# A change to a kernel

A Trainium2 kernel in Tile. Each change is traced through the code before it is run; then its result is given, and at the end why.

## The inputs

From the reference program:

~~~python
kernel_name = 'mk_adj_resnorm_d4_adj_64_5ce835'
~~~

The reference program's inputs, by name, type and shape:

~~~text
x: float32 [3327, 64]
adj: float32 [3327, 3327]
L0_gnn_t: float32 [1]
L1_gnn_att_W: float32 [128, 1]
L1_gnn_att_b: float32 [1]
L2_gnn_W: float32 [2, 128, 64]
L3_gnn_weight: float32 [64, 64]
L3_gnn_bias: float32 [64]
~~~

## The kernel

This version passes the check below. Parts that the changes do not touch are left out, as marked.

~~~python
from contextlib import ExitStack
import numpy as np
import concourse.bass as bass
import concourse.tile as tile
from concourse import mybir
from concourse.masks import make_identity
from concourse._compat import with_exitstack
F32 = mybir.dt.float32
BF16 = mybir.dt.bfloat16
I16 = mybir.dt.int16
I32 = mybir.dt.int32
AF = mybir.ActivationFunctionType
ALU = mybir.AluOpType
AX = mybir.AxisListType
PSUM = bass.MemoryType.PSUM
P = 128
N = 3327
NB = 26
NP = NB * P
D = 64
CW = 416
HALF = NP // 2
NBH = NB // 2
def slot(jb):
    return 2 * (jb % NBH) + jb // NBH
CPH = HALF // CW
QW = NP // 4
CPQ = QW // CW
EARLY = 4
LATE = 2
UNDER_WAY = 4
LN_EPS = 1e-5
MIN_NORM = 1e-15
ATANH_MAX = float(np.float32(1.0 - 1e-7))
MAX_NORM = 1.0 - 0.004
MIN_DIST2 = 1e-7
MAX_EXP = 43.0
NEAR = 63.0
CUBIC_LEAD = -0.4082944518361063
CUBIC_ROOT = -1.39229596292
CUBIC_SHIFT = 0.0453813261445
CUBIC_REST = 1.75705840270866
NEIGH = 100
GROUP = 3
LEAD = 3
STEP = float(2**7)
@with_exitstack
def kernel_body(
    ctx: ExitStack,
    tc: tile.TileContext,
    x_in: bass.AP,
# ... lines 52 to 58 left out
):
    nc = tc.nc
    const = ctx.enter_context(tc.tile_pool(name="const", bufs=1))
    small = ctx.enter_context(tc.tile_pool(name="small", bufs=2))
    xpool = ctx.enter_context(tc.tile_pool(name="xpool", bufs=2))
    early = ctx.enter_context(tc.tile_pool(name="early", bufs=1))
    x0 = xpool.tile([P, NB, D], F32, tag="x", name="x0")
    for h in range(2):
        nc.sync.dma_start(
            x0[:, h::2, :], x_in[h * HALF : (h + 1) * HALF].rearrange("(c p) d -> p c d", p=P)
        )
    ident = const.tile([P, P], F32, name="ident")
    make_identity(nc, ident)
    attw_sb = const.tile([D, 2], F32, name="attw_sb")
    w2_dg = const.tile([P, 4, P], F32, name="w2_dg")
    w3_dg = const.tile([P, P], F32, name="w3_dg")
    b3_sb = const.tile([P, 1], F32, name="b3_sb")
    nc.vector.memset(w2_dg, 0.0)
    nc.vector.memset(w3_dg, 0.0)
    nc.vector.memset(b3_sb, 0.0)
    attb_sb = const.tile([P, 1], F32, name="attb_sb")
    with nc.allow_non_contiguous_dma(reason="two short columns"):
        nc.scalar.dma_start(attw_sb, att_w.rearrange("(t d) o -> d (t o)", d=D))
        for h in range(2):
            rows = slice(h * D, (h + 1) * D)
            nc.scalar.dma_start(
                w2_dg[rows, :, rows], w2.rearrange("k (t p) d -> p (k t) d", p=D)
            )
            nc.scalar.dma_start(w3_dg[rows, rows], w3)
        nc.scalar.dma_start(b3_sb[:D, :], b3.rearrange("(d o) -> d o", o=1))
    nc.scalar.dma_start(attb_sb, att_b.partition_broadcast(P))
    wl_neg = const.tile([D, P], F32, name="wl_neg")
    nc.vector.memset(wl_neg, -1.0)
    nc.vector.tensor_scalar(wl_neg, wl_neg, attw_sb[:, 0:1], None, ALU.mult)
    attw_dg = const.tile([P, 4], F32, name="attw_dg")
    w_last = const.tile([P, 4], F32, name="w_last")
    nc.vector.memset(attw_dg, 0.0)
    nc.vector.memset(w_last, 0.0)
    with nc.allow_non_contiguous_dma(reason="short columns"):
        for h in range(2):
            rows, two = slice(h * D, (h + 1) * D), slice(2 * h, 2 * h + 2)
            nc.scalar.dma_start(
                attw_dg[rows, two], att_w.rearrange("(t d) o -> d (t o)", d=D)
# ... lines 102 to 107 left out
    ones = const.tile([P, 1], F32, name="ones")
    nc.vector.memset(ones, 1.0)
    real = const.tile([P, NB], F32, name="real")
# ... lines 111 to 115 left out
    tri_f = const.tile([P, P], F32, name="tri_f")
# ... lines 117 to 125 left out
    tri = const.tile([P, P], BF16, name="tri")
    nc.vector.tensor_copy(tri, tri_f)
    rest = const.tile([P, P], BF16, name="rest")
    nc.vector.tensor_scalar(rest, tri_f, -1.0, -STEP, ALU.mult, ALU.add)
    center = const.tile([P, P], F32, name="center")
    nc.vector.memset(center, 0.0)
    for h in range(2):
        rows = slice(h * D, (h + 1) * D)
        nc.vector.memset(center[rows, rows], -1.0 / D)
    nc.vector.tensor_tensor(center, center, ident, ALU.add)
    center2 = const.tile([P, D], F32, name="center2")
    nc.vector.tensor_tensor(center2, center[:, :D], center[:, D:], ALU.add)
    nc.vector.tensor_scalar(w3_dg, w3_dg, float(2**27), None, ALU.mult)
    all_m = const.tile([P, P], F32, name="all_m")
    nc.vector.tensor_copy(all_m, ident)
    for h in range(2):
        rows, last = slice(h * D, (h + 1) * D), slice((h + 1) * D - 1, (h + 1) * D)
        nc.vector.tensor_scalar(all_m[rows, last], ident[rows, last], -1.0, None, ALU.add)
    def block(pool, jb, **kw):
        at = pool.tile([P, NP], F32, **kw)
        nc.sync.dma_start(at, adjT[jb * P : (jb + 1) * P, :])
        return at
    kept = {jb: block(early, jb, name=f"kept_{jb}") for jb in range(NB - EARLY, NB)}
    def bc(v, width=D):
        return v.unsqueeze(2).to_broadcast([P, NB, width])
    def stat(tag):
        return small.tile([P, NB], F32, tag=tag, name=tag)
    def dot(nat, a, b, tag):
        prod = nat.tile([P, NB, D], F32, tag="prod", name=f"prod_{tag}")
        if a is b:
            nc.scalar.activation(prod, a, AF.Square)
        else:
            nc.vector.tensor_tensor(prod, a, b, ALU.mult)
        r = stat(tag)
        nc.vector.tensor_reduce(r, prod, axis=AX.X, op=ALU.add)
        return r
    last_sqrt = [None]
    def rsqrt(v, tag, w=NB):
        r0 = stat(f"{tag}_r0")[:, :w]
        last_sqrt[0] = nc.scalar.activation(r0, v, AF.Sqrt)
        nc.vector.reciprocal(r0, r0)
        t = stat(f"{tag}_t")[:, :w]
        nc.vector.tensor_tensor(t, v, r0, ALU.mult)
        nc.vector.tensor_tensor(t, t, r0, ALU.mult)
        nc.vector.tensor_scalar(t, t, -0.5, 1.5, ALU.mult, ALU.add)
        r = stat(f"{tag}_r")[:, :w]
        nc.vector.tensor_tensor(r, r0, t, ALU.mult)
        return r
    def layernorm(nat, h, xn):
        mean = stat("ln_mean")
        nc.vector.tensor_reduce(mean, h, axis=AX.X, op=ALU.add)
        nc.vector.tensor_scalar(mean, mean, 1.0 / D, None, ALU.mult)
        nc.vector.tensor_tensor(h, h, bc(mean), ALU.subtract)
        var = dot(nat, h, h, "ln_var")
        nc.vector.tensor_scalar(var, var, 1.0 / D, LN_EPS, ALU.mult, ALU.add)
        nc.vector.tensor_tensor(xn, h, bc(rsqrt(var, "ln")), ALU.mult)
    def to_columns(ps, src, width, dst, name):
        for g in range(0, NB, 4):
            n = min(4, NB - g)
            pt = ps.tile([P, 4 * P], F32, tag="pt", name=f"pt_{name}_{g}")
            for c in range(n):
                nc.tensor.transpose(pt[:width, c * P : (c + 1) * P], src[:, slot(g + c), :], ident)
            copy = nc.vector.tensor_copy if (g // 4) % 2 else nc.scalar.copy
            copy(dst[:width, g * P : (g + n) * P], pt[:width, : n * P])
    def by_half(v):
        return v.rearrange("p (n h) d -> p n h d", h=2)
    def stack_columns(ps, src, dst, name):
        pairs = by_half(src)
        for g in range(0, NBH, 4):
            n = min(4, NBH - g)
            pt = ps.tile([P, 4 * P], F32, tag="pt", name=f"pt_{name}_{g}")
            for c in range(n):
                nc.tensor.transpose(
                    pt[:, c * P : (c + 1) * P],
                    pairs[:, g + c].rearrange("p h d -> p (h d)"),
                    ident,
                )
            copy = nc.vector.tensor_copy if (g // 4) % 2 else nc.scalar.copy
            copy(dst[:, g * P : (g + n) * P], pt[:, : n * P])
    def unstack_rows(ps, src, name):
        for g in range(0, NBH, 4):
            n = min(4, NBH - g)
            pt = ps.tile([P, 4, 2, D], F32, tag="pr", name=f"pr_{name}_{g}")
            for c in range(n):
                nc.tensor.transpose(
                    pt[:, c].rearrange("p h d -> p (h d)"),
                    src[:, (g + c) * P : (g + c + 1) * P],
                    ident,
                )
            yield g, n, pt[:, :n]
    def add_halves(acc, w, at, start, stop):
        for c in range(CPH):
            for h in range(2):
                o = h * HALF + c * CW
                nc.tensor.matmul(
                    acc[c][h * D : (h + 1) * D, :], w, at[:, o : o + CW], start=start, stop=stop
                )
    def to_rows(ps, src, width, name):
        per = 512 // width
        for g, n in ((0, 7), (7, 6), (13, 7), (20, 6)):
            pt = ps.tile([P, per, width], F32, tag="pr", name=f"pr_{name}_{g}")
            for c in range(n):
                nc.tensor.transpose(
                    pt[:, c, :], src[:width, (g + c) * P : (g + c + 1) * P], ident[:width, :width]
                )
            yield g, n, pt[:, :n, :]
    @with_exitstack
    def layers(ctx, x2, kept, ready, ahead_ctx, strm):
        nat = ctx.enter_context(tc.tile_pool(name="nat", bufs=1))
        cols = ctx.enter_context(tc.tile_pool(name="cols", bufs=2))
        l3m = ctx.enter_context(tc.tile_pool(name="l3m", bufs=4))
        in_order = ctx.enter_context(ExitStack())
        in_order.enter_context(tc.manual_schedule(engines={mybir.EngineType.PE}))
        groups = [(g, min(4, NBH - g)) for g in range(0, NBH, 4)]
        def to_stack(ps, src, dst, g, n, copy, name):
            pt = ps.tile([P, 4 * P], F32, tag="pt", name=f"pt_{name}_{g}")
            for c in range(n):
                nc.tensor.transpose(
                    pt[:, c * P : (c + 1) * P],
                    by_half(src)[:, g + c].rearrange("p h d -> p (h d)"), ident,
                )
            copy(dst[:, g * P : (g + n) * P], pt[:, : n * P])
        def node_products(ps, hT, w, g, n, name):
            pt = ps.tile([P, 4, 2, D], F32, tag="pn", name=f"pn_{name}_{g}")
            for c in range(n):
                nc.tensor.matmul(
                    pt[:, c].rearrange("p h d -> p (h d)"),
                    hT[:, (g + c) * P : (g + c + 1) * P], w, start=True, stop=True,
                )
            return pt[:, :n]
        x3 = xpool.tile([P, NB, D], F32, tag="x", name="x3")
        hT = cols.tile([P, HALF], F32, tag="hT", name="hT_0")
        with tc.tile_pool(name="l2p", bufs=2, space=PSUM) as l2p, tc.tile_pool(
            name="l2a", bufs=CPH, space=PSUM
        ) as l2a:
            for g, n in groups:
                to_stack(l2p, x2, hT, g, n, nc.scalar.copy, "x2")
            for k in range(2):
                hw = nat.tile([P, NB, D], F32, tag="hw", name=f"hw_{k}")
                nxt = cols.tile([P, HALF], F32, tag="hT", name=f"hT_{k + 1}")
                acc = [l2a.tile([P, CW], F32, tag="acc", name=f"acc2_{k}_{c}") for c in range(CPH)]
                for c, (g, n) in enumerate(groups):
                    pn = node_products(l2p, hT, w2_dg[:, 2 * k, :], g, n, f"l2_{k}")
                    nc.vector.tensor_copy(by_half(hw)[:, g : g + n], pn)
                    nc.tensor.matmul(
                        acc[c], w2_dg[:, 2 * k + 1, :], hT[:, c * CW : (c + 1) * CW],
                        start=True, stop=False,
                    )
                warm = small.tile([P, 1], F32, tag="warm", name=f"warm_{k}")
                nc.scalar.activation(warm, ones, AF.Tanh)
                def add(c, jb, at, last):
                    for h in range(2):
                        o = h * HALF + c * CW
                        nc.tensor.matmul(
                            acc[c][h * D : (h + 1) * D, :], hw[:, slot(jb), :], at[:, o : o + CW],
                            start=False, stop=last,
                        )
                stay = list(kept)
                others = [jb for jb in range(NB) if jb not in kept and jb not in ready]
                share = -(-len(others) // (len(stay) - 2))
                order = list(ready)
                for i, jb in enumerate(stay[:-2]):
                    order += [jb] + others[i * share : (i + 1) * share]
                seen = {}
                for jb in order:
                    at = ready.get(jb, kept.get(jb))
                    if at is None:
                        at = seen[jb] = block(strm, jb, tag="at", name=f"at_l2_{k}_{jb}")
                    for c in range(CPH):
                        add(c, jb, at, False)
                for c in range(CPH):
                    for jb in stay[-2:]:
                        add(c, jb, kept[jb], jb == stay[-1])
                    nc.scalar.activation(nxt[:, c * CW : (c + 1) * CW], acc[c], AF.Tanh)
                ready = {jb: seen[jb] for jb in list(seen)[-UNDER_WAY:]}
                hT = nxt
        ahead_ctx.close()
        l3n = ctx.enter_context(tc.tile_pool(name="l3n", bufs=1, reuse_waits="tile"))
        hid = l3n.tile([P, NB, D], F32, name="hid")
        sq = l3n.tile([P, NB, D], F32, name="sq")
        var = stat("l_var")
        xT = cols.tile([P, HALF], F32, tag="hT", name="xT_3")
        s12 = l3n.tile([P, NB, 2, D], BF16, name="s12")
        s3 = l3n.tile([P, NB, D], BF16, name="s3")
        l3w = ctx.enter_context(tc.tile_pool(name="l3w", bufs=2, reuse_waits="tile"))
        l3c = ctx.enter_context(
            tc.tile_pool(name="l3c", bufs=1, space=PSUM, reuse_waits="tile")
        )
        cnt = [l3c.tile([P, 2, 512], F32, name=f"cnt_{c}")[:, :, :CW] for c in range(2)]
        steps = [(h, jb) for h in range(2) for jb in range(NB - 1, -1, -1)]
        mask, ws = {}, {}
        def masks(q):
            if q >= len(steps):
                return
            h, jb = steps[q]
            half = slice(h * HALF, (h + 1) * HALF)
            if jb in kept and jb >= NB - EARLY:
                at = kept[jb][:, half]
            else:
                at = l3w.tile([P, HALF], F32, tag="ah", bufs=4, name=f"ah_{h}_{jb}")
                nc.sync.dma_start(at, adjT[jb * P : (jb + 1) * P, half])
            mask[q] = l3m.tile([P, HALF], BF16, tag="mask", name=f"mask_{h}_{jb}")
            nc.vector.tensor_scalar(mask[q], at, 0.0, None, ALU.not_equal)
        def count(c, mat, q, start):
            for e in range(2):
                of = slice((2 * c + e) * CW, (2 * c + e + 1) * CW)
                nc.tensor.matmul(
                    cnt[c][:, e, :], mat, mask[q][:, of], start=start,
                    stop=(mat is tri), skip_group_check=True,
                )
        def read(q):
            if q >= len(steps):
                return
            h, jb = steps[q]
            for c in range(2):
                w = l3w.tile(
                    [P, 2, CW], BF16, tag=f"w{c}", bufs=LEAD + GROUP + 2, name=f"w_{h}_{jb}_{c}"
                )
                if c:
                    nc.vector.tensor_scalar(w.bitcast(I16), cnt[c], 0.0, None, ALU.max)
                else:
                    nc.scalar.activation(w.bitcast(I16), cnt[c], AF.Relu)
                ws[q, c] = w
        def advance(c, q):
            if q + 1 >= len(steps):
                return
            first = steps[q + 1][1] == NB - 1
            if not first:
                count(c, rest, q, False)
            count(c, tri, q + 1, first)
        def rsqrt_of(v, w):
            nc.vector.tensor_scalar(v, v, 1.0 / D, LN_EPS, ALU.mult, ALU.add)
            return rsqrt(v, "ln", w)
        def spread(v, n):
            return v.unsqueeze(2).to_broadcast([P, n, D])
        masks(0)
        masks(1)
        with tc.tile_pool(name="l3t", bufs=1, space=PSUM, reuse_waits="tile") as l3t:
            for g, n in groups:
                pr = l3t.tile([P, 4, 2, D], F32, tag="pr", bufs=2, name=f"pr_h2_{g}")
                for c in range(n):
                    nc.tensor.matmul(
                        pr[:, c].rearrange("p h d -> p (h d)"),
                        hT[:, (g + c) * P : (g + c + 1) * P], center, start=True, stop=True,
                    )
                sl = slice(2 * g, 2 * (g + n))
                nc.vector.tensor_tensor(
                    hid[:, sl], pr[:, :n].rearrange("p n h d -> p (n h) d"), x2[:, sl], ALU.add
                )
                nc.scalar.activation(sq[:, sl], hid[:, sl], AF.Square)
                nc.vector.tensor_reduce(var[:, sl], sq[:, sl], axis=AX.X, op=ALU.add)
            for part in (groups[:2], groups[2:]):
                sl = slice(2 * part[0][0], 2 * (part[-1][0] + part[-1][1]))
                w = sl.stop - sl.start
                r = rsqrt_of(var[:, sl], w)
                for g, n in part:
                    s = slice(2 * g, 2 * (g + n))
                    o = s.start - sl.start
                    nc.vector.tensor_tensor(
                        x3[:, s], hid[:, s], spread(r[:, o : o + 2 * n], 2 * n), ALU.mult
                    )
            for c in range(2):
                count(c, tri, 0, True)
            for q in range(LEAD):
                read(q)
                masks(q + 2)
                for c in range(2):
                    advance(c, q)
            rr = nat.tile([P, NB, D], F32, tag="hw", name="rr")
            for i, (g, n) in enumerate(groups):
                copy = nc.vector.tensor_copy if i % 2 else nc.scalar.copy
                to_stack(l3t, x3, xT, g, n, copy, "x3")
                pn = node_products(l3t, xT, w3_dg, g, n, "l3").rearrange("p n h d -> p (n h) d")
                sl = slice(2 * g, 2 * (g + n))
                nc.scalar.copy(s12[:, sl, 0, :], pn)
                nc.vector.tensor_tensor(rr[:, sl], pn, s12[:, sl, 0, :], ALU.subtract)
                nc.scalar.copy(s12[:, sl, 1, :], rr[:, sl])
                nc.gpsimd.tensor_tensor(s3[:, sl], rr[:, sl], s12[:, sl, 1, :], ALU.subtract)
        l3a = ctx.enter_context(
            tc.tile_pool(name="l3a", bufs=2, space=PSUM, reuse_waits="tile")
        )
        x4 = xpool.tile([P, NB, D], F32, tag="x", name="x4")
        acc, later = {}, []
        def acc_tile(name):
            return l3a.tile([P, 2, 512], F32, tag="acc", name=name)
        def products(q, c):
            h, jb = steps[q]
            first, last = jb == NB - 1, jb == 0
            if first:
                acc[h, c] = acc_tile(f"acc3_{h}_{c}")[:, :, :CW]
            def high(q, c):
                for e in range(2):
                    nc.tensor.matmul(
                        acc[h, c][:, e, :], s12[:, slot(jb)].rearrange("p t d -> p (t d)"),
                        ws[q, c][:, e, :], start=first, stop=last,
                    )
            later.append((q, c))
            if not last:
                high(q, c)
            if c and (len(later) == 2 * GROUP or last):
                for ql, cl in later:
                    for e in range(2):
                        nc.tensor.matmul(
                            acc[h, cl][e * D : (e + 1) * D, e, :], s3[:, slot(steps[ql][1]), :],
                            ws[ql, cl][:, e, :], start=False, stop=False,
                        )
                later.clear()
                if last:
                    high(q, 0)
                    high(q, 1)
        def sums_out(h):
            accT = cols.tile([P, HALF], F32, tag="hT", name=f"accT_{h}")
            to = [
                accT[:, 2 * c * CW : 2 * (c + 1) * CW].rearrange("p (e k) -> p e k", e=2)
                for c in range(2)
            ]
            nc.scalar.activation(to[0], acc[h, 0], AF.Identity, bias=b3_sb)
            nc.vector.tensor_scalar(to[1], acc[h, 1], b3_sb, None, ALU.add)
            return accT
        def half_out(h, accT):
            pr = acc_tile(f"pr_o_{h}").rearrange("p e k -> p (e k)")[:, : NBH * D]
            pr = pr.rearrange("p (n d) -> p n d", d=D)
            xh, hh, sh = (by_half(t)[:, :, h] for t in (x3, hid, sq))
            for b in range(NBH):
                nc.tensor.matmul(
                    pr[:, b, :], accT[:, b * P : (b + 1) * P], center2, start=True, stop=True
                )
            v = small.tile([P, NBH], F32, tag="v_out", name=f"v_out_{h}")
            for s in (slice(0, 8), slice(8, NBH)):
                nc.vector.tensor_tensor(hh[:, s], pr[:, s], xh[:, s], ALU.add)
                nc.scalar.activation(sh[:, s], hh[:, s], AF.Square)
                nc.vector.tensor_reduce(v[:, s], sh[:, s], axis=AX.X, op=ALU.add)
            r = rsqrt_of(v, NBH)
            xo = by_half(x4)[:, :, h]
            for s in (slice(0, 8), slice(8, NBH)):
                nc.vector.tensor_tensor(xo[:, s], hh[:, s], spread(r[:, s], s.stop - s.start), ALU.mult)
                o = h * HALF
                last = min(s.stop, (N - o) // P)
                nc.sync.dma_start(
                    out[o + s.start * P : o + last * P].rearrange("(c p) d -> p c d", p=P),
                    xo[:, s.start : last],
                )
                if last < s.stop:
                    nc.sync.dma_start(out[o + last * P :], xo[: N - o - last * P, last])
        accT = None
        for q in range(LEAD, len(steps) + LEAD + 1):
            read(q)
            masks(q + 2)
            p = q - LEAD if q < NB + LEAD else q - LEAD - 1
            for c in range(2):
                if q < len(steps):
                    advance(c, q)
                if q != NB + LEAD:
                    products(p, c)
            if q == NB + LEAD - 1:
                accT = sums_out(0)
            if q == NB + LEAD:
                half_out(0, accT)
        half_out(1, sums_out(1))
    x1 = xpool.tile([P, NB, D], F32, tag="x", name="x1")
    with tc.tile_pool(name="l0", bufs=1) as l0:
        hid = l0.tile([P, NB, D], F32, name="hid0")
        nc.vector.tensor_scalar(hid, x0, 0.9, None, ALU.mult)
        layernorm(l0, hid, x1)
    with tc.tile_pool(name="l1", bufs=1) as l1:
        aa = l1.tile([P, NB], F32, name="aa")
        g1 = l1.tile([P, NB], F32, name="g1")
        ga = l1.tile([P, NB], F32, name="ga")
        xn2 = l1.tile([P, NB], F32, name="xn2")
        xn = l1.tile([P, NB], F32, name="xn")
        rxn = l1.tile([P, NB], F32, name="rxn")
        gs = l1.tile([P, NB], F32, name="gs")
        gs2 = l1.tile([P, NB], F32, name="gs2")
        gk = l1.tile([P, NB], F32, name="gk")
        lpn = l1.tile([P, NB], F32, name="lpn")
        flag = l1.tile([1, 1], I32, name="flag")
        with tc.tile_pool(name="l1a", bufs=1) as l1a, tc.tile_pool(
            name="l1ap", bufs=1, space=PSUM
        ) as l1ap:
            prod = l1a.tile([P, NB, D], F32, tag="prod", name="prod_a")
            nc.scalar.activation(prod, x1, AF.Square)
            nc.vector.tensor_reduce(aa, prod, axis=AX.X, op=ALU.add)
            low = stat("low")
            nc.vector.scalar_tensor_tensor(
                low, aa, NEAR, real, op0=ALU.is_lt, op1=ALU.mult
            )
            lows = small.tile([P, 1], F32, tag="lows", name="lows")
            nc.vector.tensor_reduce(lows, low, axis=AX.X, op=ALU.add)
            n_low = l1ap.tile([1, 1], F32, tag="low", name="n_low")
            nc.tensor.matmul(n_low, lows, ones, start=True, stop=True)
            nc.vector.tensor_copy(flag, n_low)
            nc.vector.tensor_scalar(g1, aa, -1.0, 1.0, ALU.mult, ALU.add)
# ... lines 518 to 520 left out
            nc.vector.tensor_scalar(gs, g1, MIN_NORM, -256.0, ALU.max, ALU.mult)
            n2 = stat("n2")
            nc.vector.tensor_scalar(n2, aa, MIN_DIST2, None, ALU.max)
            rn = rsqrt(n2, "pn")
            pn = stat("pn")
            nc.vector.tensor_tensor(pn, n2, rn, ALU.mult)
            nc.vector.tensor_scalar(pn, pn, ATANH_MAX, None, ALU.min)
            lm = stat("lm")
            with tc.issue_after(last_sqrt[0].ins):
                nc.scalar.activation(lpn, pn, AF.Ln, bias=1.0, scale=1.0)
                nc.scalar.activation(lm, pn, AF.Ln, bias=1.0, scale=-1.0)
            nc.vector.tensor_tensor(lpn, lpn, lm, ALU.subtract)
            nc.vector.tensor_tensor(lpn, lpn, rn, ALU.mult)
            nc.vector.tensor_scalar(lpn, lpn, 0.5, None, ALU.mult)
        def near_sphere(mT):
            with tc.tile_pool(name="n1", bufs=1) as n1:
                ljT = n1.tile([P, NP], F32, name="ljT")
                riT = n1.tile([P, HALF], F32, name="riT")
                lb = n1.tile([P, NP], F32, name="lb")
                xv = n1.tile([P, NB, D], F32, name="xv")
                rb = n1.tile([P, NB], F32, name="rb")
                dl = n1.tile([P, NB], F32, name="dl")
                al = n1.tile([P, NB], F32, name="al")
                with tc.tile_pool(name="n1a", bufs=1) as n1a, tc.tile_pool(
                    name="n1p", bufs=2, space=PSUM
                ) as n1p:
                    a3 = aa.unsqueeze(2)
                    nc.vector.reciprocal(ga, g1)
                    nc.vector.tensor_tensor(gk, gs, ga, ALU.mult)
                    nc.vector.tensor_tensor(gs2, gs, gs, ALU.mult)
                    g2 = stat("g2n")
                    nc.vector.tensor_scalar(g2, ga, -2.0, None, ALU.mult)
                    ri = n1a.tile([P, NB, D], F32, name="ri")
# ... lines 554 to 558 left out
                    lj = n1a.tile([P, NB, 2, D], F32, name="lj")
# ... lines 560 to 565 left out
                    for g in range(0, NB, 4):
                        n = min(4, NB - g)
                        pt = n1p.tile([P, 4 * P], F32, tag="pt", name=f"pt_lj_{g}")
                        for c in range(n):
                            nc.tensor.transpose(
                                pt[:, c * P : (c + 1) * P],
                                lj[:, slot(g + c)].rearrange("p e d -> p (e d)"),
# ... lines 573 to 576 left out
                    pr = n1p.tile([P, NBH, 2, 2], F32, tag="pr", bufs=1, name="pr")
# ... lines 578 to 590 left out
                    for g in range(0, NB, 4):
                        n = min(4, NB - g)
                        pl = n1p.tile([P, 4 * P], F32, tag="pl", name=f"pl_{g}")
# ... lines 594 to 614 left out
                TW = [P, 2, CW]
                with tc.tile_pool(name="n1w", bufs=2) as n1w, tc.tile_pool(
                    name="n1c", bufs=1, space=PSUM
                ) as n1c, tc.tile_pool(name="n1q", bufs=3, space=PSUM) as n1q:
                    def load(cp, jb):
                        at = n1w.tile([P, 2, 2 * CW], F32, tag="at", bufs=4, name=f"at1_{cp}_{jb}")
                        rows = adjT[jb * P : (jb + 1) * P, :].rearrange("p (h k) -> p h k", h=2)
                        nc.sync.dma_start(at, rows[:, :, cp * 2 * CW : (cp + 1) * 2 * CW])
                        return at
                    tiles = [(cp, jb, ci) for cp in range(2) for jb in range(NB) for ci in range(2)]
                    us, pqs, a_s, accs = {}, {}, {}, {}
                    def attention(pair):
# ... lines 627 to 630 left out
                        sg = n1w.tile([P, 2, 2 * CW], F32, tag="sg", name=f"sg_{pair}")
# ... lines 632 to 635 left out
                        for ci in range(2):
                            of = slice(ci * CW, (ci + 1) * CW)
                            u = n1w.tile(TW, F32, tag="u", bufs=4, name=f"u_{pair}_{ci}")
                            nc.gpsimd.tensor_tensor(u, sg[:, :, of], at[:, :, of], ALU.mult)
                            us[2 * pair + ci] = u
                    def products(t):
                        if t >= len(tiles):
                            return
                        cp, jb, ci = tiles[t]
                        c = 2 * cp + ci
                        pq = n1q.tile([P, 2, 512], F32, tag="pq", name=f"pq_{t}")[:, :, :CW]
                        for h in range(2):
                            rows = slice(h * D, (h + 1) * D)
                            nc.tensor.matmul(
                                pq[:, h, :], ljT[rows, jb * P : (jb + 1) * P],
                                riT[rows, c * CW : (c + 1) * CW], start=True, stop=True,
                            )
                        pqs[t] = pq
                    def linear(t):
                        if t >= len(tiles):
                            return
                        one = slice(slot(tiles[t][1]), slot(tiles[t][1]) + 1)
                        a_s[t] = n1w.tile(TW, F32, tag="a", bufs=3, name=f"a_{t}")
                        nc.vector.scalar_tensor_tensor(
                            a_s[t], pqs[t], dl[:, one], us.pop(t), op0=ALU.add, op1=ALU.mult
                        )
                        nc.scalar.activation(
                            pqs[t], pqs[t], AF.Square, bias=al[:, one], scale=ga[:, one]
                        )
                    def gather(t):
                        cp, jb, ci = tiles[t]
                        v = n1w.tile(TW, F32, tag="v", name=f"v_{t}")
# ... lines 668 to 671 left out
                        if jb == 0:
                            accs[cp, ci] = n1c.tile(
# ... lines 674 to 697 left out
        def near_end(mT, x2):
            with tc.tile_pool(name="l1e", bufs=1) as l1e, tc.tile_pool(
                name="l1m", bufs=4, space=PSUM
            ) as l1m, tc.tile_pool(name="l1t", bufs=1, space=PSUM) as l1t:
                groups = [(g, min(4, NBH - g)) for g in range(0, NBH, 4)]
                pms = []
                tt = l1t.tile([P, NBH, 2], F32, name="tt")
                prod = l1e.tile([P, NB, D], F32, name="prod_xm")
                sqm = l1e.tile([P, NB, D], F32, name="prod_mm")
                for g, n in groups:
                    pm = l1m.tile([P, 4, 2, D], F32, tag="pm", name=f"pm_{g}")
# ... lines 709 to 725 left out
                def st(tag):
                    return l1e.tile([P, NB], F32, name=f"e_{tag}")
                def of(op, a, b, tag):
                    r = st(tag)
                    vec(r, a, b, op)
                    return r
                def lin(a, scale, shift, tag, op=ALU.add):
                    r = st(tag)
                    sca(r, a, scale, shift, mul, op)
                    return r
# ... lines 736 to 771 left out
                def norm2(al, be, tag):
                    r = of(mul, al, p, f"{tag}_r")
                    bea = of(mul, be, aa, f"{tag}_b")
                    stt(r, r, 2.0, bea, op0=mul, op1=add)
                    vec(r, r, be, mul)
                    t = of(mul, al, al, f"{tag}_t")
                    vec(t, t, q, mul)
                    vec(r, r, t, add)
                    return r
# ... lines 781 to 792 left out
                bx = l1e.tile([P, NB, D], F32, name="bx")
                for (g, n), pm in zip(groups, pms):
                    sl = slice(2 * g, 2 * (g + n))
                    def one(v):
                        return v[:, sl].unsqueeze(2).to_broadcast([P, 2 * n, D])
# ... lines 798 to 800 left out
        def any_norm(m):
            with tc.tile_pool(name="g1", bufs=1) as gp:
                mT = gp.tile([D + 1, NP], F32, name="mTg")
                xv = gp.tile([P, NB, D + 1], F32, name="xvg")
                nrb = gp.tile([P, NB], F32, name="nrb")
                xrT = gp.tile([D + 2, NP], F32, name="xrT")
                xdT = gp.tile([D + 2, NP], F32, name="xdT")
                xeT = gp.tile([D + 2, NP], F32, name="xeT")
                lneg = gp.tile([P, NP], F32, name="lneg")
                a3 = aa.unsqueeze(2)
                with tc.tile_pool(name="g1a", bufs=1) as ga_, tc.tile_pool(
                    name="g1ap", bufs=2, space=PSUM
                ) as gap:
                    for k, (scale, dst) in enumerate(((1.0, xrT), (-2.0, xdT), (-2.0, xeT))):
                        aug = ga_.tile([P, NB, D + 2], F32, tag="aug", bufs=1, name=f"aug{k}")
# ... lines 816 to 822 left out
                    xtan = ga_.tile([P, NB, D], F32, name="xtan")
                    nc.vector.tensor_tensor(xtan, x1, bc(lpn), ALU.mult)
                    xtT = ga_.tile([D, NP], F32, name="xtT")
                    to_columns(gap, xtan, D, xtT, "xt")
                    for c in range(NP // CW):
                        pl = gap.tile([P, CW], F32, tag="pl", name=f"plg_{c}")
# ... lines 829 to 832 left out
                    pr = gap.tile([P, NB], F32, tag="prj", name="prj")
# ... lines 834 to 839 left out
                with tc.tile_pool(name="g1w", bufs=1) as gw, tc.tile_pool(
                    name="g1acc", bufs=1, space=PSUM
                ) as gacc, tc.tile_pool(name="g1p", bufs=2, space=PSUM) as gpp:
                    for q in range(NP // CW):
                        of = slice(q * CW, (q + 1) * CW)
                        acc = gacc.tile([D + 1, CW], F32, tag="acc", name=f"accg_{q}")
                        for jb in range(NB):
                            k = f"{q}_{jb}"
                            at = gw.tile([P, CW], F32, tag="at", bufs=2, name=f"atg_{k}")
                            nc.sync.dma_start(at, adjT[jb * P : (jb + 1) * P, of])
                            den = gpp.tile([P, CW], F32, tag="den", name=f"den_{k}")
                            dist = gpp.tile([P, CW], F32, tag="dist", name=f"dist_{k}")
# ... lines 852 to 854 left out
                            sg = gw.tile([P, CW], F32, tag="sg", name=f"sgg_{k}")
# ... lines 856 to 864 left out
                            dm = gw.tile([P, CW], F32, tag="dm", name=f"dm_{k}")
# ... lines 866 to 869 left out
                            pq = gw.tile([P, CW], F32, tag="pq", name=f"pqg_{k}")
                            stt(pq, dist, MIN_DIST2, dm, op0=ALU.max, op1=ALU.mult)
                            y0 = gw.tile([P, CW], F32, tag="y0", name=f"y0_{k}")
                            act(y0, pq, AF.Ln)
                            act(y0, y0, AF.Exp, scale=-0.5)
                            z = gw.tile([P, CW], F32, tag="z", name=f"z_{k}")
# ... lines 876 to 878 left out
                            st = gw.tile([P, CW], F32, tag="st", name=f"st_{k}")
# ... lines 880 to 883 left out
                            lp = gw.tile([P, CW], F32, tag="lp", name=f"lp_{k}")
# ... lines 885 to 888 left out
                            v = gw.tile([P, CW], F32, tag="v", name=f"vg_{k}")
# ... lines 890 to 894 left out
                with tc.tile_pool(name="g1t", bufs=2, space=PSUM) as gt:
# ... lines 896 to 898 left out
        def any_end(m, x2):
            with tc.tile_pool(name="l1e", bufs=1) as l1e:
# ... lines 901 to 906 left out
                u = l1e.tile([P, NB, D], F32, name="u")
                tmp = l1e.tile([P, NB, D], F32, name="tmp")
# ... lines 909 to 938 left out
                nc.vector.tensor_scalar(pf, rsqrt(on2, "on"), MAX_NORM, 1.0, ALU.mult, ALU.min)
# ... lines 940 to 942 left out
        def blocks_ahead(arm):
            ahead_ctx = arm.enter_context(ExitStack())
            late = ahead_ctx.enter_context(
                tc.tile_pool(name="late", bufs=1, side="right", reuse_waits="tile")
            )
            strm = ahead_ctx.enter_context(
                tc.tile_pool(name="strm", bufs=UNDER_WAY, side="right", reuse_waits="tile")
# ... lines 950 to 957 left out
        with tc.If(n_below == 0) as norms:
            with ExitStack() as arm:
                x2 = xpool.tile([P, NB, D], F32, tag="x", name="x2")
                with tc.tile_pool(name="n1m", bufs=1) as n1m:
                    mT = n1m.tile([P, HALF], F32, name="mT")
# ... lines 963 to 966 left out
        with norms.Else():
            with ExitStack() as arm:
                x2 = xpool.tile([P, NB, D], F32, tag="x", name="x2_any")
                with tc.tile_pool(name="g1m", bufs=1) as g1m:
                    m = g1m.tile([P, NB, D + 1], F32, name="m")
# ... lines 972 to 975 left out
def kernel(x, adj, L0_gnn_t, L1_gnn_att_W, L1_gnn_att_b, L2_gnn_W, L3_gnn_weight, L3_gnn_bias):
# ... lines 977 to 992 left out
    args = [
        nc.dram_tensor(name, a.shape, mybir.dt.from_np(a.dtype), kind="ExternalInput").ap()
        for name, a in arrays.items()
    ]
    args.append(nc.dram_tensor("out_0", (N, D), F32, kind="ExternalOutput").ap())
# ... lines 998 to 1002 left out
~~~

## The check

Each version is built for the chip and then run in the instruction-level simulator with its race detector on. The run must end, and the outputs must be finite and agree with the reference within bounds. A version can fail by a data race, a semaphore race, a deadlock, NaN or inf, wrong values, a read of memory that it has not written, or a refusal by the build. The simulator fills memory that was never written with NaN and refuses most reads of bytes that still belong to an earlier tile. Tile gives a tile its slot at its first write; tiles of one tag take their slots in the order in which the code first writes them, while other ready work may be reordered; a deadlock over slots is found when the kernel is built.

## Change 1, to the kernel above

~~~diff
--- before.py
+++ after.py
@@ -43,6 +43,7 @@
 NEIGH = 100
 GROUP = 3
 LEAD = 3
+AHEAD = 3
 STEP = float(2**7)
 @with_exitstack
 def kernel_body(
@@ -233,7 +234,7 @@
     def layers(ctx, x2, kept, ready, ahead_ctx, strm):
         nat = ctx.enter_context(tc.tile_pool(name="nat", bufs=1))
         cols = ctx.enter_context(tc.tile_pool(name="cols", bufs=2))
-        l3m = ctx.enter_context(tc.tile_pool(name="l3m", bufs=4))
+        l3m = ctx.enter_context(tc.tile_pool(name="l3m", bufs=AHEAD + 3))
         in_order = ctx.enter_context(ExitStack())
         in_order.enter_context(tc.manual_schedule(engines={mybir.EngineType.PE}))
         groups = [(g, min(4, NBH - g)) for g in range(0, NBH, 4)]
@@ -293,25 +294,12 @@
                         at = seen[jb] = block(strm, jb, tag="at", name=f"at_l2_{k}_{jb}")
                     for c in range(CPH):
                         add(c, jb, at, False)
-                for c in range(CPH):
+                for c in range(CPH) if k == 0 else reversed(range(CPH)):
                     for jb in stay[-2:]:
                         add(c, jb, kept[jb], jb == stay[-1])
                     nc.scalar.activation(nxt[:, c * CW : (c + 1) * CW], acc[c], AF.Tanh)
                 ready = {jb: seen[jb] for jb in list(seen)[-UNDER_WAY:]}
                 hT = nxt
-        ahead_ctx.close()
-        l3n = ctx.enter_context(tc.tile_pool(name="l3n", bufs=1, reuse_waits="tile"))
-        hid = l3n.tile([P, NB, D], F32, name="hid")
-        sq = l3n.tile([P, NB, D], F32, name="sq")
-        var = stat("l_var")
-        xT = cols.tile([P, HALF], F32, tag="hT", name="xT_3")
-        s12 = l3n.tile([P, NB, 2, D], BF16, name="s12")
-        s3 = l3n.tile([P, NB, D], BF16, name="s3")
-        l3w = ctx.enter_context(tc.tile_pool(name="l3w", bufs=2, reuse_waits="tile"))
-        l3c = ctx.enter_context(
-            tc.tile_pool(name="l3c", bufs=1, space=PSUM, reuse_waits="tile")
-        )
-        cnt = [l3c.tile([P, 2, 512], F32, name=f"cnt_{c}")[:, :, :CW] for c in range(2)]
         steps = [(h, jb) for h in range(2) for jb in range(NB - 1, -1, -1)]
         mask, ws = {}, {}
         def masks(q):
@@ -319,7 +307,7 @@
                 return
             h, jb = steps[q]
             half = slice(h * HALF, (h + 1) * HALF)
-            if jb in kept and jb >= NB - EARLY:
+            if jb in kept:
                 at = kept[jb][:, half]
             else:
                 at = l3w.tile([P, HALF], F32, tag="ah", bufs=4, name=f"ah_{h}_{jb}")
@@ -358,49 +346,91 @@
             return rsqrt(v, "ln", w)
         def spread(v, n):
             return v.unsqueeze(2).to_broadcast([P, n, D])
-        masks(0)
-        masks(1)
-        with tc.tile_pool(name="l3t", bufs=1, space=PSUM, reuse_waits="tile") as l3t:
-            for g, n in groups:
-                pr = l3t.tile([P, 4, 2, D], F32, tag="pr", bufs=2, name=f"pr_h2_{g}")
+        for q in range(AHEAD + 3):
+            masks(q)
+        ahead_ctx.close()
+        kept = {jb: at for jb, at in kept.items() if jb >= NB - EARLY}
+        l3n = ctx.enter_context(tc.tile_pool(name="l3n", bufs=1, reuse_waits="tile"))
+        hid = l3n.tile([P, NB, D], F32, name="hid")
+        sq = l3n.tile([P, NB, D], F32, name="sq")
+        var = stat("l_var")
+        xT = cols.tile([P, HALF], F32, tag="hT", name="xT_3")
+        s12 = l3n.tile([P, NB, 2, D], BF16, name="s12")
+        s3 = l3n.tile([P, NB, D], BF16, name="s3")
+        rr = nat.tile([P, NB, D], F32, tag="hw", name="rr")
+        l3w = ctx.enter_context(tc.tile_pool(name="l3w", bufs=2, reuse_waits="tile"))
+        l3c = ctx.enter_context(
+            tc.tile_pool(name="l3c", bufs=1, space=PSUM, reuse_waits="tile")
+        )
+        cnt = [l3c.tile([P, 2, 512], F32, name=f"cnt_{c}")[:, :, :CW] for c in range(2)]
+        with tc.tile_pool(name="l3t", bufs=4, space=PSUM, reuse_waits="tile") as l3t:
+            def ps(name):
+                return l3t.tile([P, 4 * P], F32, tag="ps", name=name)
+            def residual(g, n):
+                pr = ps(f"pr_h2_{g}")
                 for c in range(n):
                     nc.tensor.matmul(
-                        pr[:, c].rearrange("p h d -> p (h d)"),
-                        hT[:, (g + c) * P : (g + c + 1) * P], center, start=True, stop=True,
+                        pr[:, c * P : (c + 1) * P], hT[:, (g + c) * P : (g + c + 1) * P], center,
+                        start=True, stop=True,
                     )
                 sl = slice(2 * g, 2 * (g + n))
                 nc.vector.tensor_tensor(
-                    hid[:, sl], pr[:, :n].rearrange("p n h d -> p (n h) d"), x2[:, sl], ALU.add
+                    hid[:, sl], pr[:, : n * P].rearrange("p (n d) -> p n d", d=D), x2[:, sl], ALU.add
                 )
                 nc.scalar.activation(sq[:, sl], hid[:, sl], AF.Square)
                 nc.vector.tensor_reduce(var[:, sl], sq[:, sl], axis=AX.X, op=ALU.add)
-            for part in (groups[:2], groups[2:]):
-                sl = slice(2 * part[0][0], 2 * (part[-1][0] + part[-1][1]))
-                w = sl.stop - sl.start
-                r = rsqrt_of(var[:, sl], w)
+            def scaled(part):
+                sl = slice(2 * part[-1][0], 2 * (part[0][0] + part[0][1]))
+                r = rsqrt_of(var[:, sl], sl.stop - sl.start)
                 for g, n in part:
                     s = slice(2 * g, 2 * (g + n))
                     o = s.start - sl.start
                     nc.vector.tensor_tensor(
                         x3[:, s], hid[:, s], spread(r[:, o : o + 2 * n], 2 * n), ALU.mult
                     )
-            for c in range(2):
-                count(c, tri, 0, True)
-            for q in range(LEAD):
-                read(q)
-                masks(q + 2)
-                for c in range(2):
-                    advance(c, q)
-            rr = nat.tile([P, NB, D], F32, tag="hw", name="rr")
-            for i, (g, n) in enumerate(groups):
-                copy = nc.vector.tensor_copy if i % 2 else nc.scalar.copy
-                to_stack(l3t, x3, xT, g, n, copy, "x3")
-                pn = node_products(l3t, xT, w3_dg, g, n, "l3").rearrange("p n h d -> p (n h) d")
+            def turned(g, n, copy):
+                pt = ps(f"pt_x3_{g}")
+                for c in range(n):
+                    nc.tensor.transpose(
+                        pt[:, c * P : (c + 1) * P],
+                        by_half(x3)[:, g + c].rearrange("p h d -> p (h d)"), ident,
+                    )
+                copy(xT[:, g * P : (g + n) * P], pt[:, : n * P])
+            def factor(g, n):
+                pn = ps(f"pn_l3_{g}")
+                for c in range(n):
+                    nc.tensor.matmul(
+                        pn[:, c * P : (c + 1) * P], xT[:, (g + c) * P : (g + c + 1) * P], w3_dg,
+                        start=True, stop=True,
+                    )
+                pn = pn[:, : n * P].rearrange("p (n d) -> p n d", d=D)
                 sl = slice(2 * g, 2 * (g + n))
                 nc.scalar.copy(s12[:, sl, 0, :], pn)
                 nc.vector.tensor_tensor(rr[:, sl], pn, s12[:, sl, 0, :], ALU.subtract)
                 nc.scalar.copy(s12[:, sl, 1, :], rr[:, sl])
                 nc.gpsimd.tensor_tensor(s3[:, sl], rr[:, sl], s12[:, sl, 1, :], ALU.subtract)
+            def counts(q):
+                read(q)
+                for c in range(2):
+                    advance(c, q)
+            last, second = groups[:1:-1], groups[1::-1]
+            for g, n in last + second:
+                residual(g, n)
+            scaled(last)
+            scaled(second)
+            for c in range(2):
+                count(c, tri, 0, True)
+            counts(0)
+            turned(*last[0], nc.scalar.copy)
+            turned(*last[1], nc.vector.tensor_copy)
+            counts(1)
+            factor(*last[0])
+            factor(*last[1])
+            turned(*second[0], nc.scalar.copy)
+            turned(*second[1], nc.vector.tensor_copy)
+            counts(2)
+            factor(*second[0])
+            factor(*second[1])
         l3a = ctx.enter_context(
             tc.tile_pool(name="l3a", bufs=2, space=PSUM, reuse_waits="tile")
         )
@@ -451,14 +481,22 @@
                     pr[:, b, :], accT[:, b * P : (b + 1) * P], center2, start=True, stop=True
                 )
             v = small.tile([P, NBH], F32, tag="v_out", name=f"v_out_{h}")
-            for s in (slice(0, 8), slice(8, NBH)):
+            parts = (slice(0, 8), slice(8, NBH))
+            yield
+            for s in parts:
                 nc.vector.tensor_tensor(hh[:, s], pr[:, s], xh[:, s], ALU.add)
                 nc.scalar.activation(sh[:, s], hh[:, s], AF.Square)
+            yield
+            for s in parts:
                 nc.vector.tensor_reduce(v[:, s], sh[:, s], axis=AX.X, op=ALU.add)
+            yield
             r = rsqrt_of(v, NBH)
+            yield
             xo = by_half(x4)[:, :, h]
-            for s in (slice(0, 8), slice(8, NBH)):
-                nc.vector.tensor_tensor(xo[:, s], hh[:, s], spread(r[:, s], s.stop - s.start), ALU.mult)
+            for s in parts:
+                nc.vector.tensor_tensor(
+                    xo[:, s], hh[:, s], spread(r[:, s], s.stop - s.start), ALU.mult
+                )
                 o = h * HALF
                 last = min(s.stop, (N - o) // P)
                 nc.sync.dma_start(
@@ -467,21 +505,26 @@
                 )
                 if last < s.stop:
                     nc.sync.dma_start(out[o + last * P :], xo[: N - o - last * P, last])
-        accT = None
-        for q in range(LEAD, len(steps) + LEAD + 1):
-            read(q)
-            masks(q + 2)
-            p = q - LEAD if q < NB + LEAD else q - LEAD - 1
-            for c in range(2):
-                if q < len(steps):
-                    advance(c, q)
-                if q != NB + LEAD:
-                    products(p, c)
-            if q == NB + LEAD - 1:
-                accT = sums_out(0)
-            if q == NB + LEAD:
-                half_out(0, accT)
-        half_out(1, sums_out(1))
+                yield
+        first_out = None
+        with tc.manual_schedule(engines={mybir.EngineType.DVE, mybir.EngineType.Activation}):
+            for q in range(LEAD, len(steps) + LEAD + 1):
+                read(q)
+                masks(q + AHEAD)
+                p = q - LEAD if q < NB + LEAD else q - LEAD - 1
+                for c in range(2):
+                    if q < len(steps):
+                        advance(c, q)
+                    if q != NB + LEAD:
+                        products(p, c)
+                if q == NB + LEAD - 1:
+                    accT = sums_out(0)
+                if q == NB + LEAD:
+                    first_out = half_out(0, accT)
+                if first_out is not None:
+                    next(first_out, None)
+        for _ in half_out(1, sums_out(1)):
+            pass
     x1 = xpool.tile([P, NB, D], F32, tag="x", name="x1")
     with tc.tile_pool(name="l0", bufs=1) as l0:
         hid = l0.tile([P, NB, D], F32, name="hid0")
~~~

### Trace

1. Hunks in order.
 - `AHEAD = 3`: new constant.
 - `l3m` goes from 4 to 6 buffers (tag `mask`).
 - In layer 2, the closing loop over `acc[c]` runs 3,2,1,0 for k = 1.
 - `ahead_ctx.close()` and the pools `l3n`, `l3w`, `l3c` move below the helpers.
 - `masks` takes any block in `kept`, the late ones too.
 - `masks(0)`..`masks(5)` are written before the close; `kept` is then filtered.
 - `l3t` becomes four one-bank buffers of tag `ps`. The prologue is regrouped into `residual`, `scaled`, `turned`, `factor`, `counts`.
 - `half_out` becomes a generator.
 - The main loop runs under `manual_schedule` for DVE and Activation, with `masks(q + AHEAD)`.

2. Names at the early `masks` calls. `steps[0..5]` is h = 0 with jb = 25, 24, 23, 22, 21, 20. Does any of them take the `else` branch, which uses `l3w` before it is bound? `EARLY` gives 22..25 through `kept = {jb: block(early, ...) ...}`. Blocks 21 and 20 must come from the `late` pool; its key lines in `blocks_ahead` are left out, as is the call. What is printed: `LATE = 2`, the old guard `jb >= NB - EARLY` (so `kept` held lower keys), and `AHEAD + 3` = 6 = EARLY + LATE. These are consistent with keys 20 and 21, though the printed lines do not prove it. The residual risk is a NameError at the build.

3. Lifetime of the late blocks. The reads `at = kept[jb][:, half]` are traced before `ahead_ctx.close()`, so each late tile has its mask read among its accessors before its bytes go to `l3n` or `l3w`. After the close, `kept = {... if jb >= NB - EARLY}` rebinds the local that `masks` closes over. At h = 1, step 30 (jb = 21) therefore loads through `ah`, and no stale late tile is read.

4. Mask slots. Trips: 0..5 fill six slots. The loop starts at q = LEAD = 3 with `masks(6)`, which takes the slot of mask 0. Mask 0 is read by `count(c, tri, 0, True)` and by `rest` in `counts(0)`, both earlier on PE. Middle: q = 29 writes mask 32 into the slot of 26, whose last reader is `advance(c, 26)` at q = 26. Last: q = 48 writes mask 51; later calls return. `advance(c, q)` needs mask q+1, which exists since q+1 ≤ q+3. No index is skipped between 5 and 6.

5. SBUF while the right side is still open: early 53248, xpool 13312, nat 6656, cols 13312, l3m 19968, late 26624, strm 53248, which is 186368 bytes. Constants, `small` and `l1` add something over ten thousand, part of them unprinted. The limit is about 208 KiB = 212992, so more than 5 KiB remains. After the close `l3n` and `l3w` need about 76.5 thousand, less than what the right side freed.

6. PSUM. `l2p` (pt, pn, two each) plus four `acc` is eight banks, and both close before the new calls. Then `cnt` takes 4 banks and `l3t` takes 4 × one bank; 4 × 128 fp32 is exactly 2 KiB. `l3a` (2 × two banks) comes after `l3t` closes. The total stays at eight.

7. Group indices. `groups` = (0,4),(4,4),(8,4),(12,1). `groups[:1:-1]` = (12,1),(8,4); `groups[1::-1]` = (4,4),(0,4). `scaled(last)`: slice 16..26, width 10, offsets 8 and 0. `scaled(second)`: 0..16, offsets 8 and 0. All 26 rows of `hid`, `var` and `x3` are covered. `turned` writes xT columns g·128 and on, and `factor` reads the same group only, after its `turned` in each of four pairs. Thus `xT`, `s12` and `s3` are fully written before `products(0, ...)`.

8. Reversed `acc` order. Each c still receives both `stay[-2:]` blocks with `stop` on the last, then its Tanh. `hT_2` is complete over c = 3..0; `residual(12,1)` reads columns 1536..1663, inside c = 3. Ordering is by data, so the reversal affects time only.

9. Prologue order on PE: four residuals take the four `ps` slots; `count(tri,0)`; `counts(0)`; `turned(12)` takes the slot of pr_12, freed by its DVE add. That add waits on nothing later on PE. `advance(c,0)` waits on `read(0)`, which needs only `cnt` and a free `w` slot. No cycle appears. `GpSimd` still handles SBUF tensors only (`rr`, `s12`, `s3`), in line with the Trainium skill's PSUM page.

10. The generator and the `acc` slots. Tag `acc` has two slots: acc(0,0)→A, acc(0,1)→B, pr_o_0→A, acc(1,0)→B, acc(1,1)→A. `first_out` starts at q = 29; the first `next` issues the matmuls into pr_o_0 and yields before the adds. At q = 30 `products(26, 1)` is traced as the first write of acc(1,1), while the adds `hh = pr + xh` are traced only after it. Is that a deadlock over slot A?

11. Following that wait. PE at q = 30: `advance(0,30)`, `products(26,0)`, `advance(1,30)`, `products(26,1)`, which waits for the release of pr_o_0, hence for both adds. DVE in order at q = 30: `read(30)` c = 1 (needs `advance(1,29)`), `masks(33)` (needs its DMA and the slot of 27), then the adds (need the pr_o_0 matmuls of q = 29 and `x3`). None waits on `products(26,1)`. ACT: `read(30)` then the Squares, likewise free. The wait runs one way and the adds complete, as releases depend on all accessors, including later-traced ones.

12. Remaining yields. q = 31: reduces wait for the Squares of q = 30. q = 32: `rsqrt_of` alternates DVE and ACT Sqrt with no PE need. q = 33 and 34: the two `xo` products and their stores. `next(first_out, None)` is harmless after exhaustion; the final `for` drains half 1.

13. `w` slots under fixed ACT/DVE order. There are 8. Before `read(q)` of the first half, products have reached q−4, and flushes at least q−6; the slot needed is q−8. After the pause, products reach q−5 and flushes q−7. At q = 30 all of 0..25 is flushed through `last`. The ring suffices.

14. `sums_out(0)` at q = 28 follows `read(28)` and `masks(31)`; it needs the acc matmuls of p = 25, already on PE. `accT_0` takes the slot of `hT_2`, read last by the residuals; `accT_1` takes xT's. `rr` takes the `hw` slot after layer 2's matmuls. Each of these waits points backward.

15. Weighing. Every traced chain orders its accesses and none closes a cycle. The riskiest new access is acc(1,1) over pr_o_0's banks, closed by `hh[:, s], pr[:, s], xh[:, s]` being independent of PE's stalled matmul. Next is the unseen set of late keys, which would end in a build refusal if it differed from 20 and 21. The forecast is that the version should pass.

Verdict before the run: it passes the check (chance of passing: 77 in 100).

### Result

The version deadlocked.

~~~text
DeadlockException: Deadlock detected!
Tile x4_2850 (needed by I-3611, InstTensorTensor from kernel.py::497) is waiting for a slot of tag 'x' of pool 'xpool' (bufs=2); all of that tag's slots are held by x1_137, x3_2079.
Tile ah_1_10_3711 (needed by I-3712, InstDMACopy from kernel.py::314) is waiting for a slot of tag 'ah' of pool 'l3w' (bufs=4); all of that tag's slots are held by ah_1_11_3691, ah_1_12_3671, ah_1_13_3639, ah_1_14_3617.
If the tiles on a line above must be live at the same time, raise bufs= for their tag or give some of them another tag.
  line 1041, in kernel: with tile.TileContext(nc) as tc:
~~~

## Trying a fix

Line one: `x4`, first written by `xo` in `half_out(0)`, finds tag `x`'s two slots held by `x1` and `x3`. `x1` likely stays held because both arms use it; `x3` is still read by `hh = pr + xh` of `half_out(1)`. Previously that `xo` could slip behind those adds. The new `manual_schedule` for DVE fixes it at trip 33, ahead of later masks, on whose products those adds depend: a cycle. Line two follows: steps 37 to 40, `ah_1_14` to `ah_1_11`, hold four `ah` slots, since their mask reads are traced from trip 34; step 41, `ah_1_10`, waits. A repair must give `x4` a slot whose last use precedes the loop. `nat`'s `hw` slot, same shape, holds `rr`, last used in `factor`; raising `xpool`'s bufs costs space.

~~~diff
--- before.py
+++ after.py
@@ -435,5 +435,5 @@
             tc.tile_pool(name="l3a", bufs=2, space=PSUM, reuse_waits="tile")
         )
-        x4 = xpool.tile([P, NB, D], F32, tag="x", name="x4")
+        x4 = nat.tile([P, NB, D], F32, tag="hw", name="x4")
         acc, later = {}, []
         def acc_tile(name):
~~~

`rr` is last read by the subtractions and copies of the prologue, all written before the ordered loop, so the write of `x4` at trip 33 waits only on earlier work. No bytes are added, and the `hw` order becomes `hw_0`, `hw_1`, `rr`, `x4`. Other tags written in the loop (`acc`, `hT`, `v_out`, the `ln` statistics) wait on earlier uses. A second fault hidden behind the deadlock, such as a race, remains possible but less likely. Chance of passing: 88 in 100.

The patched version passed the check.

The run confirms that moving `x4` to the `hw` slot removes the deadlock and that no second fault showed in the check; the patched version was not run on a chip. The patch cures the fault for the check and keeps the whole change, fixed order included. It adds a wait of `x4` on the last use of `rr`, which lies before the loop. The message shows that `x1` still holds its slot at `x4`'s first write; only the reason given, that both arms use it, was inferred, partly from left-out lines. Two statements of the try need correcting. Not every `acc` tile waits on an earlier-written use: `acc(1,1)` waits on the adds that read `pr_o_0`, which are written after its first matmul and which, as step 11 found, do not wait for it. A slot whose last use precedes the loop is also not the only repair: a slot whose release waits on nothing behind the `xo` writes would do, and so would `xo` writes placed after the last reads of `x3`.

## Why change 1 failed

The deciding rule is that a first write needs a free slot, and that a slot is freed only after all accessors of the tile in it, later-traced ones included. The first half comes from the check's stated slot rules, the second from Tile's releases. Before the change DVE was not held to the written order inside the loop, so the `xo` writes could be postponed past the last read of `x3`.

On a chip. The build stops while the instructions are being ordered, so no program exists and nothing reaches a chip.

The trace in hindsight. Step 12 went wrong: "q = 33 and 34: the two `xo` products and their stores" was closed without asking which slot `x4` takes at its first write there. Step 11 followed in-order DVE for the `acc` slots, and step 14's "Each of these waits points backward" covered `cols` and `nat` but not `xpool`. Step 15's "none closes a cycle" therefore fails, and its riskiest access was the wrong one.

The printed code shows `xpool` with `bufs=2`, tag `x` on `x3` and `x4`, and `xh` taken from `x3` in the second half, after the loop. It also shows `x1` read in `any_norm`, in the other arm. That was enough to raise the question of which slot would be free at q = 33.

The byte totals, mask steps and `w` ring in steps 4, 5 and 13 hold.

To carry over. When a change fixes the order of an engine's instructions, check each first write on that engine for a free slot, and see whether the accesses that must end before that slot is released, in later code or the other arm of an `If`, stand behind it on the same engine or wait for work that does.
